# A change to a kernel

A Trainium2 kernel in raw Bass. Each change is traced through the code before it is run; then its result is given, and at the end why.

## The inputs

From the reference program:

~~~python
kernel_name = 'mk_xattn_ffn_d4_seqx_r4_e07c26'
~~~

The reference program's inputs, by name, type and shape:

~~~text
x: float32 [2, 1024, 256]
ctx_1024: float32 [2, 77, 256]
mask_BxSxS2_bk1: bool [2, 1024, 77]
mask_BxS2_bk0: bool [2, 77]
L0_xattn_Wq: float32 [16, 16, 64]
L0_xattn_bq: float32 [16, 64]
L0_xattn_Wk: float32 [16, 16, 64]
L0_xattn_bk: float32 [16, 64]
L0_xattn_Wv: float32 [16, 16, 64]
L0_xattn_bv: float32 [16, 64]
L0_xattn_Wo: float32 [256, 1024]
L0_xattn_bo: float32 [256]
L0_ffn_router_w: float32 [64, 256]
L0_ffn_w_gate: float32 [64, 256, 192]
L0_ffn_w_up: float32 [64, 256, 192]
L0_ffn_w_down: float32 [64, 192, 256]
L0_ffn_ws_gate_up: float32 [256, 384]
L0_ffn_ws_down: float32 [192, 256]
L1_xattn_Wq: float32 [256, 256]
L1_xattn_bq: float32 [256]
L1_xattn_Wk: float32 [256, 256]
L1_xattn_bk: float32 [256]
L1_xattn_Wv: float32 [256, 256]
L1_xattn_bv: float32 [256]
L1_xattn_Wo: float32 [256, 256]
L1_xattn_bo: float32 [256]
L1_ffn_wqkv: float32 [2, 256, 1536]
L1_ffn_q_scale: float32 [2, 64]
L1_ffn_k_scale: float32 [2, 64]
L1_ffn_wo: float32 [2, 512, 256]
L1_ffn_ln_g: float32 [2, 256]
L1_ffn_ln_b: float32 [2, 256]
L1_ffn_w1: float32 [2, 256, 1364]
L1_ffn_b1: float32 [2, 1364]
L1_ffn_w2: float32 [2, 682, 256]
L1_ffn_b2: float32 [2, 256]
L2_xattn_Wq: float32 [256, 256]
L2_xattn_bq: float32 [256]
L2_xattn_Wk: float32 [256, 256]
L2_xattn_bk: float32 [256]
L2_xattn_Wv: float32 [256, 256]
L2_xattn_bv: float32 [256]
L2_xattn_Wo: float32 [256, 256]
L2_xattn_bo: float32 [256]
L2_ffn_Wg: float32 [256, 8]
L2_ffn_W1: float32 [8, 256, 1024]
L2_ffn_b1: float32 [8, 1024]
L2_ffn_W2: float32 [8, 1024, 256]
L2_ffn_b2: float32 [8, 256]
L3_xattn_Wq: float32 [256, 1024]
L3_xattn_Wkv: float32 [256, 2048]
L3_xattn_Wo: float32 [1024, 256]
L3_xattn_bo: float32 [256]
L3_ffn_Wg: float32 [256, 8]
L3_ffn_bg: float32 [8]
L3_ffn_W1: float32 [8, 256, 1024]
L3_ffn_b1: float32 [8, 1024]
L3_ffn_W2: float32 [8, 1024, 256]
L3_ffn_b2: float32 [8, 256]
~~~

## The kernel

This version passes the check below. Parts that the changes do not touch are left out, as marked.

~~~python
from contextlib import ExitStack
import numpy as np
import concourse.bass as bass
from concourse import mybir
F32 = mybir.dt.float32
BF16 = mybir.dt.bfloat16
U8 = mybir.dt.uint8
U32 = mybir.dt.uint32
I32 = mybir.dt.int32
ALU = mybir.AluOpType
ACT = mybir.ActivationFunctionType
AX = mybir.AxisListType.X
P = 128
B, S, D = 2, 1024, 256
T = B * S // P
TB = S // P
J = 77
DC = D // P
# ... lines 19 to 52 left out
class Scope:
    def __init__(self, k, ctx, name):
        self.k, self.nc, self.ctx, self.name = k, k.nc, ctx, name
    def sb(self, name, shape, dt=F32):
        return self.ctx.enter_context(self.nc.sbuf_tensor(f"{self.name}_{name}", shape, dt))
    def pair(self, name, shape, dt=F32):
        return [self.sb(f"{name}{u}", shape, dt) for u in range(2)]
    def bank(self, name, width=512):
        return self.ctx.enter_context(self.nc.psum_tensor(f"{self.name}_{name}_bank", [P, width], F32))
# ... lines 62 to 65 left out
    def lasting_sems(self, name, n=2):
        return [self.k.ctx.enter_context(self.nc.semaphore(f"{self.name}_{name}{u}")) for u in range(n)]
# ... lines 68 to 106 left out
    def __init__(self, name, heads, nslot, w, parts, scale, blocks=None, mask=None):
        self.name, self.heads, self.nslot, self.w, self.parts, self.scale = name, heads, nslot, w, parts, scale
# ... lines 109 to 119 left out
class Folded:
    def __init__(self, nc, a):
        self.nrow = B * a.hj + D
        self.fold = nc.dram_tensor(f"{a.name}_dram_fold", (P, a.heads, B, DC, J), F32, kind="Internal").ap()
# ... lines 124 to 126 left out
def fold_contexts(nc, k, s, block, jobs, direct=None):
# ... lines 128 to 150 left out
    heads = [(j, h) for j in tensors for h in range(j.a.heads)]
# ... lines 152 to 319 left out
def load_x(nc, k, block, after=None):
# ... lines 321 to 325 left out
def attention(nc, k, a, d):
# ... lines 327 to 330 left out
    with ExitStack() as ctx:
        if first:
            k.folded[a.name] = Folded(nc, a)
            fold = Scope(k, ctx, a.name).sb("fold", [P, a.heads, B, DC, J])
# ... lines 335 to 341 left out
        before, k.uncombined = k.uncombined, None
# ... lines 343 to 349 left out
        if not first:
            fold = s.sb("fold", [P, a.heads, B, DC, J])
        vw = s.sb("vw", [P, B, nch, D])
        c3 = s.sb("c3", [3, B * a.hj + D], BF16)
        src = k.folded[a.name]
        fold_in, vw_in, c3_in = s.sem("foldin"), s.sem("vwin"), s.sem("c3in")
        xn, xn_t = s.pair("xn", [P, D]), s.pair("xnt", [P, DC, P])
        probs, probs_t = s.pair("probs", [P, a.hj]), s.pair("probst", [P, nch, P])
        mx, total, inv = s.pair("mx", [P, a.heads]), s.pair("total", [P, a.heads]), s.pair("inv", [P, a.heads])
        turned_ps, out_ps = s.bank("turned"), s.bank("out")
        score_ps = [s.bank(f"score{g}") for g in range(3)]
        pt_ps = [s.bank(f"pt{g}") for g in range(3)]
        quads = [range(q, min(q + 4, nch)) for q in range(0, nch, 4)]
        if a.mask:
            masked = s.sb("masked", [P, 6 * J])
            drop = s.pair("drop", [P, J], U8)
# ... lines 366 to 372 left out
        copied = s.steps("copied")
        scored = s.steps("scored", *(f"g{g}" for g in range(ngr)))
        masking = s.steps("masking", *(("mul", "add") if a.mask == "keys" else (f"g{g}" for g in range(ngr))))
        maxed = s.steps("maxed", *(f"g{g}" for g in range(ngr)))
        exped = s.steps("exped", *(f"g{g}" for g in range(ngr)))
# ... lines 378 to 382 left out
        if ahead:
# ... lines 384 to 388 left out
            routed, logged = s.steps("routed"), s.steps("logged")
        if before:
            K = before.m.top
# ... lines 392 to 401 left out
        with nc.Block() as block:
# ... lines 403 to 426 left out
            def _(dve):
# ... lines 428 to 482 left out
                def maxima(t, u):
                    dve.wait_ge(exped.sem, exped.at(t - 2, exped.names[-1]))
                    for g, (h0, h1) in enumerate(a.groups):
# ... lines 486 to 489 left out
                        nc.vector.tensor_reduce(mx[u][:, h0:h1], score_ps[g][:, 0:(h1 - h0) * J].rearrange("p (h j) -> p h j", j=J),
                                                AX, ALU.max, negate=True).then_inc(maxed.sem, 1)
                def scale(t, u):
                    dve.wait_ge(exped.sem, exped.at(t, exped.names[-1]))
# ... lines 494 to 496 left out
                    nc.vector.tensor_tensor(p3, p3, inv[u][:, :].unsqueeze(2).broadcast_to([P, a.heads, J]), ALU.mult).then_inc(scaled.sem, 1)
                def add(t, u):
                    dve.wait_ge(mixed.sem, mixed.at(t, "mixed"))
                    nc.vector.tensor_tensor(row(k.x, t), row(k.x, t), out_ps[:, 0:D], ALU.add).then_inc(added.sem, 1)
# ... lines 501 to 520 left out
                def log(t, u):
# ... lines 522 to 525 left out
                    if ahead.m.cap is None:
                        nc.vector.tensor_tensor(row(ahead.logits, t), out_ps[:, D:D + e], ahead.bias[:, :], ALU.add).then_inc(logged.sem, 1)
                    else:
                        stand_alone(dve, dve_waited)
                        nc.vector.tensor_copy(row(ahead.logits, t), out_ps[:, D:D + e]).then_inc(logged.sem, 1)
# ... lines 531 to 568 left out
            def _(act):
                for st in (copied, exped, p_copied):
                    act.sem_inc(st.sem, 2 * st.n)
                def copy_x(t, u):
                    act.wait_ge(turned.sem, turned.at(t, "turned"))
                    act.wait_ge(scored.sem, scored.at(t - 2, scored.names[-1]))
                    nc.scalar.copy(xn_t[u][:, :, :], turned_ps[:, 0:D].rearrange("p (c n) -> p c n", c=DC)).then_inc(copied.sem, 1)
                def exp(t, u):
                    act.wait_ge(p_turned.sem, p_turned.at(t - 2, p_turned.names[-1]))
                    for g, (h0, h1) in enumerate(a.groups):
                        act.wait_ge(maxed.sem, maxed.at(t, f"g{g}"))
# ... lines 580 to 582 left out
                        last.then_inc(exped.sem, 1)
# ... lines 584 to 598 left out
                def recopy(t, u):
# ... lines 600 to 602 left out
                    if ahead.m is M0:
                        nc.scalar.copy(ahead.xn_t[:, :, bass.ts(t, P)], x_t)
# ... lines 605 to 611 left out
            def _(pe):
                for st in (turned, scored, p_turned, mixed):
                    pe.sem_inc(st.sem, 2 * st.n)
                def turn(t, u):
                    pe.wait_ge(normed.sem, normed.at(t, "normed"))
                    pe.wait_ge(copied.sem, copied.at(t - 1, "copied"))
# ... lines 618 to 622 left out
                def return_x(t, u):
                    pe.wait_ge(renormed.sem, renormed.at(t, "xm"))
                    pe.wait_ge(copied.sem, last_but(copied, t, 5, "copied"))
# ... lines 626 to 629 left out
                def route_x(t, u):
# ... lines 631 to 634 left out
                    pe.wait_ge(logged.sem, logged.at(t - 1, "logged"))
                    for c in range(DC):
                        last = nc.tensor.matmul(out_ps[:, D:D + ahead.m.e], xm_t[u][:, c, :], ahead.wr[:, c, :], start=c == 0, stop=c == DC - 1)
                    last.then_inc(routed.sem, 1)
                def score(t, u):
                    pe.wait_ge(copied.sem, copied.at(t, "copied"))
                    b = t // TB
                    if isinstance(t, int) and t == 0:
                        pe.wait_ge(c3_in, 16)
                        if not first:
                            pe.wait_ge(fold_in, 16)
                    for g, (h0, h1) in enumerate(a.groups):
                        width = (h1 - h0) * J
                        pe.wait_ge(exped.sem, exped.at(t - 1, f"g{g}"))
                        nc.tensor.matmul(score_ps[g][:, 0:width], k.ones3[:, :], c3[:, bass.ds(b * a.hj + h0 * J, width)],
                                         start=True, stop=False, skip_group_check=True)
                        for c in range(DC):
                            hs = [h for h in range(h0, h1) if c in a.blocks[h]]
                            if hs:
                                last = nc.tensor.matmul(score_ps[g][:, (hs[0] - h0) * J:(hs[-1] + 1 - h0) * J].rearrange("p (h j) -> p h j", j=J),
                                                        xn_t[u][:, c, :], fold[:, hs[0]:hs[-1] + 1, bass.ds(b, 1), c, :].rearrange("p h o j -> p h (o j)"),
                                                        start=False, stop=True, skip_group_check=True)
                        last.then_inc(scored.sem, 1)
# ... lines 658 to 666 left out
                def mix(t, u):
                    b = t // TB
# ... lines 669 to 671 left out
                    if ahead and (not isinstance(t, int) or t >= 4):
                        pe.wait_ge(logged.sem, logged.at(t - 4, "logged"))
                    nc.tensor.matmul(out_ps[:, 0:D], k.ones3[:, :], c3[:, B * a.hj:], start=True, stop=False)
                    for q, cs in enumerate(quads):
                        pe.wait_ge(p_copied.sem, p_copied.at(t, f"q{q}"))
                        for c in cs:
                            n = a.chunks[c][1]
                            last = nc.tensor.matmul(out_ps[:, 0:D], probs_t[u][0:n, c, :],
# ... lines 680 to 682 left out
                if ahead:
                    for st in (returned, routed):
                        pe.sem_inc(st.sem, 2 * st.n)
                    pipeline(pe, T, *later((3, turn_p), (0, turn), (3, mix), (1, score), (5, return_x), (6, route_x)))
                else:
                    pipeline(pe, T, *later((3, turn_p), (3, mix), (1, score), (0, turn)))
# ... lines 689 to 701 left out
PROB_CHUNKS = [(c, min(P, 16 * J - c)) for c in range(0, 16 * J, P)]
HEADS_OF = [(c0 // J, (c0 + n - 1) // J + 1) for c0, n in PROB_CHUNKS]
HEAD_GROUPS = [(0, 6), (6, 12), (12, 16)]
QUADS = [range(0, 4), range(4, 8), range(8, 10)]
LH_OUT = 16 * 17
def low_rank_attention(nc, k, name, d):
    m, md = k.experts_after[name]
    E, K = m.e, m.top
# ... lines 710 to 712 left out
    with ExitStack() as ctx:
        old, old_runs = begin_stage(k)
        s = Scope(k, ctx, name)
        fold, values = s.sb("fold", [P, 16, B, J]), s.sb("values", [P, B, len(PROB_CHUNKS), 51])
        drop, masked = s.sb("drop", [P, T, J], U8), s.sb("masked", [P, 6 * J])
        c3, none3, bo3 = s.sb("c3", [3, 16 * B * J], BF16), s.sb("none3", [3, LH_OUT], BF16), s.sb("bo3", [3, D], BF16)
# ... lines 719 to 726 left out
        before16, sofar = s.sb("before16", [P, P], BF16), s.pair("sofar", [P, E])
        xn, xn_t = s.pair("xn", [P, D]), s.pair("xnt", [P, DC, P])
        probs, probs_t = s.pair("probs", [P, HJ]), s.pair("probst", [P, len(PROB_CHUNKS), P])
        mx, inv, o, o_t = s.pair("mx", [P, 16]), s.pair("inv", [P, 16]), s.pair("o", [P, D]), s.pair("ot", [P, DC, P])
        st6, mv, ve, rstd = s.pair("st", [P, 6]), s.pair("mv", [P, 2]), s.pair("ve", [P, 1]), s.pair("rstd", [P, 1])
        idx, idxf = s.pair("idx", [P, 8], U32), s.pair("idxf", [P, K])
        onehot, picked = s.pair("onehot", [P, K, E]), s.sb("picked", [P, K, E])
        chosen = s.pair("chosen", [P, E], BF16)
        slotf, over = s.sb("slotf", [P, K]), s.sb("over", [P, K])
        shifted, exped_top, sum_top, inv_top, kept = (s.sb(n, [P, T, K]) for n in ("shifted", "expedtop", "sumtop", "invtop", "kept"))
        turned_ps, out_ps = s.bank("turned"), s.bank("out")
        score_ps = [s.bank(f"score{g}") for g in range(3)]
# ... lines 739 to 745 left out
        normed, turned, copied, scored = s.sem("normed"), s.sem("turned"), s.sem("copied"), s.sem("scored")
        masking, maxed, exped = s.sem("masking"), s.sem("maxed"), s.sem("exped")
        p_turned, p_copied, valued, inverted, unloaded = s.sem("pturned"), s.sem("pcopied"), s.sem("valued"), s.sem("inverted"), s.sem("unloaded")
        o_turned, o_copied, y_made, added = s.sem("oturned"), s.sem("ocopied"), s.sem("ymade"), s.sem("added")
        restat, powered, renormed, returned, recopied = (s.sem(n) for n in ("restat", "powered", "renormed", "returned", "recopied"))
        routed, logged, ranked, summed, counted, picking, placed = (s.sem(n) for n in ("routed", "logged", "ranked", "summed", "counted", "picking", "placed"))
# ... lines 752 to 757 stand in the diff
            @block.sync
            def _(sp):
                for n0, n1 in old_runs:
                    sp.sem_clear(range(n0, n1))
                sp.dma_start(wk[:, :, :], d["wk"]).then_inc(loaded, 16)
# ... lines 763 to 770 left out
                sp.dma_start(drop[:, :, :], d["mask"].rearrange("(t p) j -> p t j", p=P)).then_inc(mask_in, 16)
# ... lines 772 to 777 left out
                sp.dma_start(c3[:, :], parts_dram.rearrange("i h n -> i (h n)")).then_inc(parts_in, 16)
                sp.dma_start(bo3[:, :], bo_dram).then_inc(parts_in, 16)
            @block.gpsimd
            def _(pool):
# ... lines 782 to 789 left out
                def power(t):
                    pool.wait_ge(restat, 3 * (t + 1))
                    nc.gpsimd.tensor_tensor(rstd[t % 2][:, :], ve[t % 2][:, :], k.minus_half[:, 0:1], ALU.pow).then_inc(powered, 1)
                def scatter(t):
                    pool.wait_ge(placed, t + 1)
                    for i in range(K):
# ... lines 796 to 806 stand in the diff
                nc.vector.memset(none3[:, :], 0.0)
                nc.vector.tensor_copy(before16[:, :], k.before[:, :])
                nc.vector.memset(sofar[0][:, :], 0.0).then_inc(rows_copied, 1)
                dve.wait_ge(rows_made, 1)
                nc.vector.tensor_copy(crow[0][:, :], out_ps[0:16, 0:B * J]).then_inc(rows_copied, 1)
                step = 0
# ... lines 813 to 824 left out
                nc.vector.tensor_tensor(brow[0][:, :], bo[:, :], out_ps[0:1, D:2 * D], ALU.add).then_inc(rows_copied, 1)
# ... lines 826 to 841 left out
                nc.vector.tensor_copy(k.mean[:, :], k.mv[:, :, 0]).then_inc(chain, 1)
                dve.wait_ge(chain, T + 3)
                dve.wait_ge(rooted, 1)
                dve.wait_ge(mask_in, 16)
                def norm(t):
                    if t >= 2:
# ... lines 848 to 863 stand in the diff
                    nc.vector.reciprocal(inv[t % 2][:, :], o_ps[:, :, 16]).then_inc(inverted, 1)
                    dve.wait_ge(inverted, T + t + 1)
                    if t >= 2:
                        dve.wait_ge(o_turned, t - 1)
                    nc.vector.tensor_tensor(o[t % 2][:, :].rearrange("p (h e) -> p h e", e=16), o_ps[:, :, 0:16],
                                            inv[t % 2][:, :].unsqueeze(2).broadcast_to([P, 16, 16]), ALU.mult).then_inc(unloaded, 1)
# ... lines 870 to 884 left out
                def log(t):
                    dve.wait_ge(routed, t + 1)
                    nc.vector.tensor_copy(ahead.logits[:, t, :], out_ps[:, LH_OUT:LH_OUT + E]).then_inc(logged, 1)
                def rank(t):
                    n = 5 * t
                    dve.wait_ge(logged, t + 1)
# ... lines 891 to 896 left out
                    nc.vector.tensor_tensor(onehot[t % 2][:, :, :], k.iota[:, 0:E].unsqueeze(1).broadcast_to([P, K, E]),
                                            idxf[t % 2][:, :].unsqueeze(2).broadcast_to([P, K, E]), ALU.is_equal).then_inc(ranked, 1)
                    dve.wait_ge(ranked, n + 4)
                    if t >= 1:
                        dve.wait_ge(counted, t)
                        dve.wait_ge(summed, t)
# ... lines 903 to 913 stand in the diff
                    nc.vector.tensor_scalar(over[:, :], ahead.pos[:, t, :], float(m.cap), NOWHERE, ALU.is_ge, ALU.mult).then_inc(picking, 1)
                    nc.vector.scalar_tensor_tensor(slotf[:, :], idxf[t % 2][:, :], float(m.stride), ahead.pos[:, t, :],
                                                   ALU.mult, ALU.add).then_inc(picking, 1)
# ... lines 917 to 938 stand in the diff
                nc.vector.tensor_scalar(kept[:, :, :], ahead.pos[:, :, :], float(m.cap), None, ALU.is_lt).then_inc(chain, 1)
                dve.wait_ge(exped, NG * T + 1)
                nc.vector.tensor_reduce(sum_top[:, :, 0], exped_top[:, :, :], AX, ALU.add).then_inc(chain, 1)
                dve.wait_ge(chain, T + 6)
                nc.vector.reciprocal(inv_top[:, :, 0], sum_top[:, :, 0]).then_inc(chain, 1)
                nc.vector.tensor_tensor(exped_top[:, :, :], exped_top[:, :, :], kept[:, :, :], ALU.mult).then_inc(chain, 1)
                dve.wait_ge(chain, T + 8)
                nc.vector.tensor_tensor(ahead.weights[:, :, :], exped_top[:, :, :], inv_top[:, :, 0:1].broadcast_to([P, T, K]), ALU.mult).then_inc(chain, 1)
                dve.wait_ge(chain, T + 9)
            @block.scalar
            def _(act):
# ... lines 950 to 952 left out
                for i in range(8):
                    act.wait_ge(kt_made, i + 1)
                    nc.scalar.activation(kt[:, i, :], score_ps[i % 3][:, 0:B * J], ACT.Identity, bias=bks[:, i:i + 1], scale=1 / 8).then_inc(kt_copied, 1)
                for h in range(16):
                    act.wait_ge(fold_made, h + 1)
                    nc.scalar.copy(fold[:, h, :, :].rearrange("p b j -> p (b j)"), pt_ps[h % 3][:, 0:B * J]).then_inc(fold_copied, 1)
                def copy_x(t):
                    act.wait_ge(turned, t + 1)
                    if t >= 2:
                        act.wait_ge(scored, NG * (t - 1))
                    nc.scalar.copy(xn_t[t % 2][:, :, :], turned_ps[:, 0:D].rearrange("p (c n) -> p c n", c=DC)).then_inc(copied, 1)
                def exp(t):
                    if t >= 2:
                        act.wait_ge(p_turned, 3 * (t - 1))
                    for g, (h0, h1) in enumerate(HEAD_GROUPS):
                        act.wait_ge(maxed, NG * t + g + 1)
                        for h in range(h0, h1):
                            last = nc.scalar.activation(probs[t % 2][:, h * J:(h + 1) * J], score_ps[g][:, (h - h0) * J:(h - h0 + 1) * J], ACT.Exp,
                                                        bias=mx[t % 2][:, h:h + 1])
                        last.then_inc(exped, 1)
# ... lines 973 to 989 left out
                def recopy(t):
                    act.wait_ge(returned, t + 1)
                    nc.scalar.copy(ahead.xn_t[:, :, t * P:(t + 1) * P], turned_ps[:, 0:D].rearrange("p (c n) -> p c n", c=DC)).then_inc(recopied, 1)
# ... lines 993 to 1004 left out
                nc.scalar.activation(exped_top[:, :, :], shifted[:, :, :], ACT.Exp).then_inc(exped, 1)
            @block.tensor
            def _(pe):
                pe.wait_ge(loaded, 64)
                for i in range(8):
# ... lines 1010 to 1012 left out
                    nc.tensor.matmul(score_ps[i % 3][:, 0:B * J], wk[r0:r0 + 32, c, :], k.ctx_t[r0:r0 + 32, c, :], start=True, stop=True).then_inc(kt_made, 1)
                pe.wait_ge(kt_copied, 8)
                for i in range(8):
                    last = nc.tensor.matmul(out_ps[0:16, 0:B * J], bq[:, i, :], kt[:, i, :], start=i == 0, stop=i == 7)
# ... lines 1017 to 1024 left out
                for i in range(8):
                    last = nc.tensor.matmul(out_ps[0:1, D:2 * D], bv[:, i:i + 1], wo[:, i, :], start=i == 0, stop=i == 7)
# ... lines 1027 to 1036 left out
                def turn(t):
                    pe.wait_ge(normed, t + 1)
                    if t >= 6:
                        pe.wait_ge(recopied, t - 5)
                    elif t >= 5:
                        pe.wait_ge(o_copied, t - 4)
                    elif t >= 1:
                        pe.wait_ge(copied, t)
# ... lines 1045 to 1064 stand in the diff
                        if t >= 1:
                            pe.wait_ge(p_copied, 3 * (t - 1) + q + 1)
                        if q == 2 and t >= 2:
                            pe.wait_ge(added, t - 1)
                        for c in cs:
                            c0, n = PROB_CHUNKS[c]
                            last = nc.tensor.transpose(pt_ps[q][0:n, (c - cs[0]) * P:(c - cs[0] + 1) * P], probs[t % 2][:, c0:c0 + n], k.ident[:, :])
                        last.then_inc(p_turned, 1)
                def value(t):
                    b = t // TB
                    if t >= 1:
# ... lines 1076 to 1083 stand in the diff
                        for c in cs:
                            (c0, n), (h0, h1) = PROB_CHUNKS[c], HEADS_OF[c]
                            last = nc.tensor.matmul(out_ps[:, 17 * h0:17 * h1], probs_t[t % 2][0:n, c, :], values[0:n, b, c, 0:17 * (h1 - h0)],
                                                    start=False, stop=True, skip_group_check=True)
                    last.then_inc(valued, 1)
                def turn_o(t):
                    pe.wait_ge(unloaded, t + 1)
                    pe.wait_ge(copied, min(t + 4, T - 1) + 1)
# ... lines 1092 to 1096 left out
                def project(t):
                    pe.wait_ge(o_copied, t + 1)
                    pe.wait_ge(p_copied, 3 * min(t + 1, T - 1) + 3)
                    if t >= 1:
                        pe.wait_ge(added, t)
                    nc.tensor.matmul(pt_ps[2][:, D:2 * D], k.ones3[:, :], bo3[:, :], start=True, stop=False)
                    for c in range(DC):
                        last = nc.tensor.matmul(pt_ps[2][:, D:2 * D], o_t[t % 2][:, c, :], wp[:, c, :], start=False, stop=c == DC - 1)
                    last.then_inc(y_made, 1)
# ... lines 1106 to 1109 left out
                        pe.wait_ge(recopied, t)
                    for c in range(DC):
                        last = nc.tensor.transpose(turned_ps[:, c * P:(c + 1) * P], ahead.rows[t % R][:, c * P:(c + 1) * P], k.ident[:, :])
                    last.then_inc(returned, 1)
                def count(t):
# ... lines 1115 to 1127 stand in the diff
                    if t >= 1:
                        pe.wait_ge(logged, t)
                    for c in range(DC):
                        last = nc.tensor.matmul(out_ps[:, LH_OUT:LH_OUT + E], ahead.xn_t[:, c, t * P:(t + 1) * P], ahead.wr[:, c, :],
                                                start=c == 0, stop=c == DC - 1, skip_group_check=True)
                    last.then_inc(routed, 1)
                for step in range(T + 8):
                    if step < T:
                        turn(step)
                    if 0 <= step - 3 < T:
                        turn_p(step - 3)
                    if 0 <= step - 4 < T:
# ... lines 1140 to 1155 stand in the diff
    E, K, G = m.e, m.top, m.group
    groups = T // G
    F = m.hidden
    HC, HP = 2, F // 2
    N = G * P
    with ExitStack() as ctx:
        s = Scope(k, ctx, m.name + "r")
        lg, pr = r.ahead.logits, s.sb("pr", [P, G, E])
        mx, tot, inv = s.sb("mx", [P, G]), s.sb("tot", [P, G]), s.sb("inv", [P, G])
        top, idx, idxf = s.sb("top", [P, G, 8]), s.sb("idx", [P, G, 8], U32), s.sb("idxf", [P, G, K])
        onehot, picked = s.sb("onehot", [P, G, K, E]), s.sb("picked", [P, G, K, E])
        mask, cum = s.pair("mask", [P, G, E]), s.pair("cum", [P, G + 1, E])
        pos, over, kept, slotf = (s.sb(n, [P, G, K]) for n in ("pos", "over", "kept", "slotf"))
        tsum, tmax, tinv, wk = s.sb("tsum", [P, G]), s.sb("tmax", [P, G]), s.sb("tinv", [P, G]), s.sb("wk", [P, G, K])
        y_ps, pos_ps = [s.bank("y0"), s.bank("y1")], s.bank("pos")
# ... lines 1171 to 1179 left out
        shifted, exped = s.steps("shifted", "max", "sub"), s.steps("exped")
        ranked = s.steps("ranked", "sum", "inv", "prob", "top", "idx", "idxf", "onehot", "mask", *(f"cum{j}" for j in range(G)))
        counted = s.steps("counted")
        placed = s.steps("placed", "picked", "pos", "tsum", "tmax", "tinv", "wk", "kept", "over", "slotf", "slot", "rows", "slots", "weights")
        gu_made, gated, hidden, y_made, added = (s.steps(n) for n in ("gumade", "gated", "hidden", "ymade", "added"))
        def per_e(ap):
            return ap.rearrange("p g k -> p (g k)").unsqueeze(2).broadcast_to([P, G * K, E])
        with nc.Block() as block:
            @block.sync
            def _(sp):
# ... lines 1190 to 1194 left out
                if m is not M0:
                    for e in range(E):
                        sp.dma_start(r.w2[:, e, :, :], d["w2"][e].rearrange("(c p) f -> p c f", p=P)).then_inc(r.w_in, 16)
            @block.gpsimd
            def _(pool):
# ... lines 1200 to 1202 left out
                def scatter(c, u):
                    pool.wait_ge(placed.sem, placed.at(c, "rows"))
                    stand_alone(pool, pool_waited)
                    for j in range(G):
                        for i in range(K):
                            nc.gpsimd.indirect_dma_start(r.xbuf[:, :], bass.IndirectOffsetOnAxis(slot[u][:, j, i:i + 1], 0), xs[u][:, j, :], None,
                                                         bounds_check=m.rows - 1, oob_is_err=False).then_inc(scattered[u], 16)
                pipeline(pool, groups, (0, scatter))
# ... lines 1211 to 1213 left out
            def _(dve):
                for st in (shifted, ranked, placed, hidden, added):
# ... lines 1216 to 1218 left out
                def rank(c, u):
# ... lines 1220 to 1222 left out
                    nc.vector.tensor_reduce(mx[:, :], lgc, AX, ALU.max).then_inc(shifted.sem, 1)
                    dve.wait_ge(shifted.sem, shifted.at(c, "max"))
                    nc.vector.tensor_tensor(lgc, lgc, mx[:, :].unsqueeze(2).broadcast_to([P, G, E]), ALU.subtract).then_inc(shifted.sem, 1)
                    dve.wait_ge(exped.sem, exped.at(c, "exped"))
                    nc.vector.tensor_reduce(tot[:, :], pr[:, :, :], AX, ALU.add).then_inc(ranked.sem, 1)
# ... lines 1228 to 1230 left out
                    nc.vector.tensor_tensor(pr[:, :, :], pr[:, :, :], inv[:, :].unsqueeze(2).broadcast_to([P, G, E]), ALU.mult).then_inc(ranked.sem, 1)
# ... lines 1232 to 1244 left out
                    nc.vector.tensor_tensor(onehot[:, :, :, :].rearrange("p g k e -> p (g k) e"),
                                            r.iota[:, 0:E].unsqueeze(1).broadcast_to([P, G * K, E]), per_e(idxf[:, :, :]), ALU.is_equal).then_inc(ranked.sem, 1)
                    done("onehot")
                    nc.vector.tensor_reduce(mask[u][:, :, :], onehot[:, :, :, :].rearrange("p g k e -> p g e k"), AX, ALU.add).then_inc(ranked.sem, 1)
                    done("mask")
                    dve.wait_ge(counted.sem, counted.at(c - 1, "counted"))
# ... lines 1251 to 1254 left out
                def place(c, u):
                    def done(name):
                        dve.wait_ge(placed.sem, placed.at(c, name))
                    dve.wait_ge(counted.sem, counted.at(c, "counted"))
                    for j in range(G):
                        last = nc.vector.tensor_tensor(picked[:, j, :, :], onehot[:, j, :, :],
                                                       pos_ps[:, j * E:(j + 1) * E].unsqueeze(1).broadcast_to([P, K, E]), ALU.mult)
                    last.then_inc(placed.sem, 1)
                    done("picked")
                    nc.vector.tensor_reduce(pos[:, :, :].rearrange("p g k -> p (g k)"), picked[:, :, :, :].rearrange("p g k e -> p (g k) e"),
                                            AX, ALU.add).then_inc(placed.sem, 1)
                    nc.vector.tensor_reduce(tsum[:, :], top[:, :, 0:K], AX, ALU.add).then_inc(placed.sem, 1)
                    done("tsum")
                    nc.vector.tensor_scalar(tmax[:, :], tsum[:, :], TOP_EPS, None, ALU.max).then_inc(placed.sem, 1)
                    done("tmax")
                    nc.vector.reciprocal(tinv[:, :], tmax[:, :]).then_inc(placed.sem, 1)
                    done("tinv")
                    nc.vector.tensor_tensor(wk[:, :, :], top[:, :, 0:K], tinv[:, :].unsqueeze(2).broadcast_to([P, G, K]), ALU.mult).then_inc(placed.sem, 1)
                    cap = float(m.cap or B * S + 1)
                    nc.vector.tensor_scalar(kept[:, :, :], pos[:, :, :], cap, None, ALU.is_lt).then_inc(placed.sem, 1)
                    nc.vector.tensor_scalar(over[:, :, :], pos[:, :, :], cap, NOWHERE, ALU.is_ge, ALU.mult).then_inc(placed.sem, 1)
                    done("over")
                    nc.vector.scalar_tensor_tensor(slotf[:, :, :], idxf[:, :, :], float(m.stride), pos[:, :, :],
                                                   ALU.mult, ALU.add).then_inc(placed.sem, 1)
                    done("slotf")
                    if m.cap is None:
                        nc.vector.tensor_copy(r.idxf[:, bass.ts(c, G), :], idxf[:, :, :]).then_inc(placed.sem, 1)
                        nc.vector.tensor_copy(r.pos[:, bass.ts(c, G), :], pos[:, :, :]).then_inc(placed.sem, 2)
                    else:
                        reuse(dve, scattered, c, u, G * K)
                        nc.vector.tensor_tensor(slot[u][:, :, :], slotf[:, :, :], over[:, :, :], ALU.add).then_inc(placed.sem, 1)
                        for j in range(G):
                            last = nc.vector.tensor_scalar(xs[u][:, j, :], row(k.x, c * G + j), col(k.mean, c * G + j), col(k.rstd, c * G + j),
                                                           ALU.subtract, ALU.mult)
                        last.then_inc(placed.sem, 1)
                        done("slot")
                        nc.vector.tensor_copy(r.slots[:, bass.ts(c, G), :], slot[u][:, :, :]).then_inc(placed.sem, 1)
                    nc.vector.tensor_tensor(r.weights[:, bass.ts(c, G), :], wk[:, :, :], kept[:, :, :], ALU.mult).then_inc(placed.sem, 1)
# ... lines 1293 to 1303 left out
                if shared:
                    pipeline(dve, groups, (0, rank), (0, place), (1, hide), (1, add), peel=2)
                else:
                    pipeline(dve, groups, (0, rank), (0, place), peel=2)
                dve.wait_ge(placed.sem, placed.at(groups - 1, "weights"))
            @block.scalar
            def _(act):
                for st in (exped, gated):
                    act.sem_inc(st.sem, 2 * st.n)
                def exp(c, u):
                    act.wait_ge(shifted.sem, shifted.at(c, "sub"))
                    act.wait_ge(ranked.sem, ranked.at(c - 1, "idx"))
                    nc.scalar.activation(pr[:, :, :], lg[:, bass.ts(c, G), :], ACT.Exp).then_inc(exped.sem, 1)
# ... lines 1317 to 1322 left out
            def _(pe):
# ... lines 1324 to 1333 left out
                def count(c, u):
                    pe.wait_ge(ranked.sem, ranked.at(c, f"cum{G - 1}"))
                    pe.wait_ge(placed.sem, placed.at(c - 1, "picked"))
                    nc.tensor.matmul(pos_ps[:, 0:G * E], r.before[:, :], mask[u][:, :, :].rearrange("p g e -> p (g e)"), start=True, stop=False)
                    nc.tensor.matmul(pos_ps[:, 0:G * E], r.ones[:, :], cum[u][:, 0:G, :].rearrange("p g e -> p (g e)"), start=False, stop=True).then_inc(counted.sem, 1)
# ... lines 1339 to 1350 left out
                else:
                    pipeline(pe, groups, (0, count))
                    if m.cap is None:
                        pe.wait_ge(placed.sem, placed.at(groups - 1, "picked"))
                        nc.tensor.matmul(pos_ps[:, 0:E], r.ones[:, :], cum[groups % 2][:, 0, :], start=True, stop=True).then_inc(r.totals, 1)
# ... lines 1356 to 1358 left out
def lay_out_slots(nc, k, m, r, pos_ps, scattered):
    E, K = m.e, m.top
    with ExitStack() as ctx:
# ... lines 1362 to 1365 left out
        onehot = s.sb("onehot", [P, T * K, E])
# ... lines 1367 to 1369 left out
        chain, normed, copied = s.sem("chain"), s.steps("normed"), s.steps("copied")
        with nc.Block() as block:
            @block.vector
            def _(dve):
# ... lines 1374 to 1401 left out
                def prepare(t, u):
# ... lines 1403 to 1405 left out
                    nc.vector.tensor_copy(slot[u][:, :], row(r.slots, t)).then_inc(copied.sem, 1)
                pipeline(dve, T, (0, prepare), peel=2)
            @block.gpsimd
            def _(pool):
                pool.wait_ge(r.zeroed, 16 * r.nzero)
                def scatter(t, u):
                    pool.wait_ge(normed.sem, normed.at(t, "normed"))
                    pool.wait_ge(copied.sem, copied.at(t, "copied"))
                    stand_alone(pool, pool_waited)
                    for i in range(K):
                        nc.gpsimd.indirect_dma_start(r.xbuf[:, :], bass.IndirectOffsetOnAxis(slot[u][:, i:i + 1], 0), xs[u][:, :], None,
                                                     bounds_check=m.rows - 1, oob_is_err=False).then_inc(scattered[u], 16)
# ... lines 1418 to 1420 left out
def narrow_experts(nc, k, m, d, r):
# ... lines 1422 to 1424 left out
    NX, NG, ND = 4, 4, 6
    with ExitStack() as ctx:
# ... lines 1427 to 1444 left out
        turned, copied, gu_made = s.sem("turned"), s.sem("copied"), s.sem("gumade")
# ... lines 1446 to 1616 left out
def wide_experts(nc, k, m, d, r):
    HC, R = m.hidden // P, m.tile
    with ExitStack() as ctx:
# ... lines 1620 to 1626 left out
        turned, copied, w1_copied = s.steps("turned"), s.steps("copied"), s.steps("w1copied")
# ... lines 1628 to 1656 left out
                    pe.wait_ge(copied.sem, copied.at(t - 2, "copied"))
# ... lines 1658 to 1661 left out
                    pe.wait_ge(copied.sem, copied.at(t, "copied"))
# ... lines 1663 to 1715 left out
def combine(nc, k, m, r, jobs):
    K = m.top
    G = 8 // K
    with ExitStack() as ctx:
# ... lines 1720 to 1724 left out
        copied = s.steps("copied")
# ... lines 1726 to 1730 left out
                    pool.wait_ge(copied.sem, copied.at(g, "copied"))
# ... lines 1732 to 1785 left out
        r.iota, r.before, r.ones = k.iota, k.before, k.ones
# ... lines 1787 to 1812 left out
LH, LD = 8, 64
# ... lines 1814 to 1823 left out
    here, before = t + (t // TB + 1), t + t // TB
# ... lines 1825 to 1827 left out
def local_attention(nc, k, d, l, y_in, y_out, lo):
    with ExitStack() as ctx:
# ... lines 1830 to 1838 left out
        mx, nb, total, inv = s.pair("mx", [P, LH]), s.pair("nb", [P, LH]), s.pair("total", [P, LH]), s.pair("inv", [P, LH])
        probs, probs_t = s.pair("probs", [P, LH, 2 * P]), s.pair("probst", [P, LH, 2, P])
        o, o_t = s.pair("o", [P, INNER]), s.pair("ot", [P, 4, P])
        score_ps = [s.bank(f"score{j}") for j in range(4)]
        q_ps, k_ps, v_ps, c_ps = s.bank("q"), s.bank("k"), s.bank("v"), s.bank("c")
        loaded, ready, h_in = s.sem("loaded"), s.sem("ready"), s.sems("hin")
        turned, copied = s.steps("turned"), s.steps("copied")
# ... lines 1846 to 1850 left out
        scored = s.steps("scored", *"0123")
        maxed = s.steps("maxed", *(f"{w}{j}" for j in range(4) for w in ("max", "bias")))
        exped = s.steps("exped", *"0123")
# ... lines 1854 to 1857 left out
        with nc.Block() as block:
# ... lines 1859 to 1987 left out
            def _(pe):
# ... lines 1989 to 1998 left out
                def project(t, u):
                    pe.wait_ge(copied.sem, copied.at(t, "copied"))
                    for i, ps in enumerate((q_ps, k_ps, v_ps)):
                        if i < 2:
                            pe.wait_ge(qk_copied.sem, qk_copied.at(t - 1, "qk"[i]))
                        else:
                            pe.wait_ge(added.sem, added.at(t - 2, "added"))
                        for c in range(DC):
                            last = nc.tensor.matmul(ps[:, :], h_t[u][:, c, :], wqkv[:, c, i * INNER:(i + 1) * INNER],
                                                    start=c == 0, stop=c == DC - 1)
                        last.then_inc(projected.sem, 1)
# ... lines 2010 to 2017 left out
                def score(t, u):
                    pe.wait_ge(qk_copied.sem, qk_copied.at(t, "k"))
                    first = 1 - (t % TB + (TB - 1)) // TB
                    for j in range(4):
                        pe.wait_ge(p_copied.sem, p_copied.at(t - 1, f"{j}"))
                        nc.tensor.matmul(score_ps[j][:, :], lo.ident16[:, :], lo.shut[:, bass.ts(first, 1), :].rearrange("p o n -> p (o n)"),
                                         start=True, stop=False, skip_group_check=True)
                    for j0 in (0, 2):
                        for i in range(2):
                            for j in (j0, j0 + 1):
                                hh = SCORE_BANKS[j][i]
                                p0 = LD * (hh % 2)
                                for w, kt in enumerate((k_t[1 - u], k_t[u])):
                                    c0 = i * 2 * P + w * P
                                    last = nc.tensor.matmul(score_ps[j][:, c0:c0 + P], q_t[u][p0:p0 + LD, hh // 2, :], kt[p0:p0 + LD, hh // 2, :],
                                                            start=False, stop=True, skip_group_check=True)
                                if i == 1:
                                    last.then_inc(scored.sem, 1)
# ... lines 2036 to 2045 left out
                    pe.wait_ge(copied.sem, copied.at(t + 1, "copied") if not isinstance(t, int) or t + 1 < T else copied.at(t, "copied"))
# ... lines 2047 to 2065 left out
def local_feed_forward(nc, k, d, l, y_in, y_out, lo):
    with ExitStack() as ctx:
# ... lines 2068 to 2083 left out
        powered, turned, copied = s.steps("powered"), s.steps("turned"), s.steps("copied")
# ... lines 2085 to 2214 left out
                    pe.wait_ge(copied.sem, copied.at(t - 2, "copied"))
# ... lines 2216 to 2221 left out
                        pe.wait_ge(copied.sem, copied.at(4 * g + 3, "copied"))
# ... lines 2223 to 2328 left out
    before, here = np.where(i > j, SHUT, 0.0), np.where(i < j, SHUT, 0.0)
# ... lines 2330 to 2344 left out
        k.ones3 = s.sb("ones3", [3, P], BF16)
        k.ctx_t = s.sb("ctxt", [P, DC, B * J])
        k.folded = {}
        k.iota, k.before, k.ones = s.sb("iota", [P, 64]), s.sb("before", [P, P]), s.sb("ones", [P, P])
# ... lines 2349 to 2417 left out
def context_rows(ctx):
    out = np.zeros((P, B, len(PROB_CHUNKS), 3, 17), ctx.dtype)
    heads = ctx.reshape(B, J, 16, 16)
# ... lines 2421 to 2505 left out
~~~

## The check

Each version is built for the chip and then run in the instruction-level simulator with its race detector on. The run must end, and the outputs must be finite and agree with the reference within bounds. A version can fail by a data race, a semaphore race, a deadlock, NaN or inf, wrong values, a read of memory that it has not written, or a refusal by the build. The simulator fills memory that was never written with NaN and refuses most reads of bytes that still belong to an earlier tile. The race detector takes semaphore waits and drains, with what follows from them, as order. Queue order serves between TensorE's matmuls and transposes, except in the row-tile case below; on another engine it does not order a compute instruction's write after an earlier compute instruction's read, whatever the distance. It also counts as data races, when nothing orders them, two engines on one PSUM bank and 32-partition quadrant, reads included; two matmuls from different row tiles of one tiling mode into one bank and quadrant; and two Pool instructions in which different Q7 cores both read or both write the same 16 partitions, the cores being counted from each operand's start partition. A wait on an engine's compute instruction covers its earlier compute instructions. Most reads of SBUF or PSUM bytes last written under another tensor's name are refused, padding included.

## Change 1, to the kernel above

~~~diff
--- before.py
+++ after.py
@@ -752,6 +752,7 @@
         parts_dram = nc.dram_tensor(f"{name}_dram_parts", (3, 16, B * J), BF16, kind="Internal").ap()
         bo_dram = nc.dram_tensor(f"{name}_dram_bo", (3, D), BF16, kind="Internal").ap()
         NG = 3
+        pos_ps = score_ps[2][:, 448:448 + E]
         def heads(ps, h0, h1):
             return ps[:, 0:(h1 - h0) * J].rearrange("p (h j) -> p h j", j=J)
         with nc.Block() as block:
@@ -796,11 +797,11 @@
                         nc.gpsimd.indirect_dma_start(k.slot_buffers[m.name][0][:, :], bass.IndirectOffsetOnAxis(ahead.slots[:, t, i:i + 1], 0),
                                                      ahead.rows[t % R][:, :], None,
                                                      bounds_check=m.rows - 1, oob_is_err=False).then_inc(ahead.scattered[t % R], 16)
-                for step in range(4, T + 8):
+                for step in range(4, T + 9):
                     if 0 <= step - 4 < T:
                         power(step - 4)
-                    if 0 <= step - 7 < T:
-                        scatter(step - 7)
+                    if 0 <= step - 8 < T:
+                        scatter(step - 8)
             @block.vector
             def _(dve):
                 nc.vector.memset(masked[:, :], MASKED).then_inc(chain, 1)
@@ -848,16 +849,15 @@
                         dve.wait_ge(turned, t - 1)
                     nc.vector.tensor_scalar(xn[t % 2][:, :], k.x[:, t, :], k.mean[:, t:t + 1], k.rstd[:, t:t + 1],
                                             ALU.subtract, ALU.mult).then_inc(normed, 1)
-                def mask_and_max(t):
-                    for g, (h0, h1) in enumerate(HEAD_GROUPS):
-                        dve.wait_ge(scored, NG * t + g + 1)
-                        nc.vector.copy_predicated(heads(score_ps[g], h0, h1), drop[:, t, :].unsqueeze(1).broadcast_to([P, h1 - h0, J]),
-                                                  masked[:, 0:(h1 - h0) * J].rearrange("p (h j) -> p h j", j=J)).then_inc(masking, 1)
+                def mask_and_max(t, g):
+                    h0, h1 = HEAD_GROUPS[g]
+                    dve.wait_ge(scored, NG * t + g + 1)
+                    nc.vector.copy_predicated(heads(score_ps[g], h0, h1), drop[:, t, :].unsqueeze(1).broadcast_to([P, h1 - h0, J]),
+                                              masked[:, 0:(h1 - h0) * J].rearrange("p (h j) -> p h j", j=J)).then_inc(masking, 1)
                     if t >= 2:
                         dve.wait_ge(exped, NG * (t - 1))
-                    for g, (h0, h1) in enumerate(HEAD_GROUPS):
-                        dve.wait_ge(masking, NG * t + g + 1)
-                        nc.vector.tensor_reduce(mx[t % 2][:, h0:h1], heads(score_ps[g], h0, h1), AX, ALU.max, negate=True).then_inc(maxed, 1)
+                    dve.wait_ge(masking, NG * t + g + 1)
+                    nc.vector.tensor_reduce(mx[t % 2][:, h0:h1], heads(score_ps[g], h0, h1), AX, ALU.max, negate=True).then_inc(maxed, 1)
                 def unload(t):
                     o_ps = out_ps[:, 0:LH_OUT].rearrange("p (h e) -> p h e", e=17)
                     dve.wait_ge(valued, t + 1)
@@ -903,11 +903,12 @@
                     nc.vector.tensor_reduce(chosen[t % 2][:, :], onehot[t % 2][:, :, :].rearrange("p k e -> p e k"), AX, ALU.max).then_inc(ranked, 1)
                     dve.wait_ge(ranked, n + 5)
                     nc.vector.tensor_tensor(sofar[1 - t % 2][:, :], sofar[t % 2][:, :], chosen[t % 2][:, :], ALU.add).then_inc(summed, 1)
+                def pick(t):
+                    dve.wait_ge(counted, t + 1)
+                    dve.wait_ge(scored, NG * (min(t + 6, T - 1) + 1))
+                    nc.vector.tensor_tensor(picked[:, :, :], onehot[t % 2][:, :, :], pos_ps.unsqueeze(1).broadcast_to([P, K, E]), ALU.mult).then_inc(picking, 1)
                 def place(t):
                     n = 4 * t
-                    dve.wait_ge(counted, t + 1)
-                    nc.vector.tensor_tensor(picked[:, :, :], onehot[t % 2][:, :, :],
-                                            out_ps[:, LH_OUT + E:LH_OUT + 2 * E].unsqueeze(1).broadcast_to([P, K, E]), ALU.mult).then_inc(picking, 1)
                     dve.wait_ge(picking, n + 1)
                     nc.vector.tensor_reduce(ahead.pos[:, t, :], picked[:, :, :], AX, ALU.add).then_inc(picking, 1)
                     dve.wait_ge(picking, n + 2)
@@ -917,22 +918,26 @@
                     dve.wait_ge(picking, n + 4)
                     nc.vector.tensor_tensor(ahead.slots[:, t, :], slotf[:, :], over[:, :], ALU.add).then_inc(placed, 1)
                 norm(0)
-                for step in range(T + 8):
+                for step in range(T + 9):
                     if 0 <= step - 2 < T:
-                        mask_and_max(step - 2)
+                        mask_and_max(step - 2, 0)
+                        mask_and_max(step - 2, 1)
+                    if 0 <= step - 8 < T:
+                        pick(step - 8)
+                    if 0 <= step - 2 < T:
+                        mask_and_max(step - 2, 2)
                     if step + 1 < T:
                         norm(step + 1)
                     if 0 <= step - 5 < T:
                         renorm(step - 5)
+                    if 0 <= step - 8 < T:
+                        place(step - 8)
                     if 0 <= step - 3 < T:
                         unload(step - 3)
                     if 0 <= step - 4 < T:
                         add(step - 4)
                     if 0 <= step - 6 < T:
                         log(step - 6)
-                    if 0 <= step - 7 < T:
-                        place(step - 7)
-                    if 0 <= step - 6 < T:
                         rank(step - 6)
                 top = ahead.top[:, :, 0:K]
                 nc.vector.tensor_tensor(shifted[:, :, :], top, ahead.top[:, :, 0:1].broadcast_to([P, T, K]), ALU.subtract).then_inc(chain, 1)
@@ -1045,20 +1050,20 @@
                     for c in range(DC):
                         last = nc.tensor.transpose(turned_ps[:, c * P:(c + 1) * P], xn[t % 2][:, c * P:(c + 1) * P], k.ident[:, :])
                     last.then_inc(turned, 1)
-                def score(t):
-                    b = t // TB
-                    pe.wait_ge(copied, t + 1)
-                    for g, (h0, h1) in enumerate(HEAD_GROUPS):
-                        if t >= 1:
-                            pe.wait_ge(exped, NG * (t - 1) + g + 1)
-                        nc.tensor.matmul(heads(score_ps[g], h0, h1), k.ones3[:, :],
-                                         c3[:, :].rearrange("i (h b j) -> i h b j", h=16, b=B)[:, h0:h1, b, :], start=True, stop=False, skip_group_check=True)
-                        for c in range(DC):
-                            hs = [h for h in range(h0, h1) if h // 8 == c]
-                            if hs:
-                                last = nc.tensor.matmul(heads(score_ps[g], h0, h1)[:, hs[0] - h0:hs[-1] + 1 - h0, :], xn_t[t % 2][:, c, :],
-                                                        fold[:, hs[0]:hs[-1] + 1, b, :], start=False, stop=True, skip_group_check=True)
-                        last.then_inc(scored, 1)
+                def score(t, g):
+                    b, (h0, h1) = t // TB, HEAD_GROUPS[g]
+                    if g == 0:
+                        pe.wait_ge(copied, t + 1)
+                    if t >= 1:
+                        pe.wait_ge(exped, NG * (t - 1) + g + 1)
+                    nc.tensor.matmul(heads(score_ps[g], h0, h1), k.ones3[:, :],
+                                     c3[:, :].rearrange("i (h b j) -> i h b j", h=16, b=B)[:, h0:h1, b, :], start=True, stop=False, skip_group_check=True)
+                    for c in range(DC):
+                        hs = [h for h in range(h0, h1) if h // 8 == c]
+                        if hs:
+                            last = nc.tensor.matmul(heads(score_ps[g], h0, h1)[:, hs[0] - h0:hs[-1] + 1 - h0, :], xn_t[t % 2][:, c, :],
+                                                    fold[:, hs[0]:hs[-1] + 1, b, :], start=False, stop=True, skip_group_check=True)
+                    last.then_inc(scored, 1)
                 def turn_p(t):
                     for q, cs in enumerate(QUADS):
                         pe.wait_ge(exped, NG * t + (2 if q == 0 else 3))
@@ -1076,8 +1081,6 @@
                         pe.wait_ge(unloaded, t)
                     if t >= 4:
                         pe.wait_ge(logged, t - 3)
-                    if t >= 5:
-                        pe.wait_ge(placed, t - 4)
                     nc.tensor.matmul(out_ps[:, 0:LH_OUT], k.ones3[:, :], none3[:, :], start=True, stop=False, skip_group_check=True)
                     for q, cs in enumerate(QUADS):
                         pe.wait_ge(p_copied, 3 * t + q + 1)
@@ -1115,13 +1118,10 @@
                     pe.wait_ge(ranked, 5 * (t + 1))
                     if t >= 1:
                         pe.wait_ge(summed, t)
-                    pe.wait_ge(unloaded, min(t + 4, T - 1) + 1)
-                    pe.wait_ge(logged, t + 1)
-                    if t >= 1:
-                        pe.wait_ge(placed, t)
-                    at = out_ps[:, LH_OUT + E:LH_OUT + 2 * E]
-                    nc.tensor.matmul(at, before16[:, :], chosen[t % 2][:, :], start=True, stop=False, skip_group_check=True)
-                    nc.tensor.matmul(at, k.ones[:, :], sofar[t % 2][:, :], start=False, stop=True, skip_group_check=True).then_inc(counted, 1)
+                        pe.wait_ge(picking, 4 * (t - 1) + 1)
+                    pe.wait_ge(exped, NG * (min(t + 5, T - 1) + 1))
+                    nc.tensor.matmul(pos_ps, before16[:, :], chosen[t % 2][:, :], start=True, stop=False, skip_group_check=True)
+                    nc.tensor.matmul(pos_ps, k.ones[:, :], sofar[t % 2][:, :], start=False, stop=True, skip_group_check=True).then_inc(counted, 1)
                 def route_x(t):
                     pe.wait_ge(recopied, t + 1)
                     pe.wait_ge(unloaded, min(t + 3, T - 1) + 1)
@@ -1140,16 +1140,19 @@
                         turn_o(step - 4)
                     if 0 <= step - 3 < T:
                         value(step - 3)
+                    if 0 <= step - 4 < T:
+                        project(step - 4)
                     if 0 <= step - 5 < T:
                         return_x(step - 5)
-                    if 0 <= step - 4 < T:
-                        project(step - 4)
-                    if 0 <= step - 7 < T:
-                        count(step - 7)
                     if 0 <= step - 6 < T:
                         route_x(step - 6)
                     if 0 <= step - 1 < T:
-                        score(step - 1)
+                        score(step - 1, 0)
+                        score(step - 1, 1)
+                    if 0 <= step - 7 < T:
+                        count(step - 7)
+                    if 0 <= step - 1 < T:
+                        score(step - 1, 2)
         old.close()
 def route(nc, k, m, d, r):
     shared = m is M0
~~~

### Trace

**Step 1. The hunks.**
- `pos_ps = score_ps[2][:, 448:448 + E]`: the position product gets a region in score bank 2.
- Pool loop: `range(4, T + 9)`, and `scatter(step - 8)` where it was `step - 7`.
- `mask_and_max(t, g)`: one group per call, semaphores `scored`, `masking`, `exped`, `maxed`.
- `pick(t)` split off `place(t)`: waits `counted`, `scored`; reads `pos_ps`, `onehot`; writes `picked`.
- DVE loop: T + 9 steps; pick between groups 1 and 2, place after renorm at step t + 8, log and rank under one `if`.
- `score(t, g)`: one group per call, `copied` waited only for g 0.
- `value`: the wait on `placed` is removed.
- `count`: waits on `unloaded`, `logged`, `placed` removed; waits on `picking`, `exped` added; output `pos_ps`.
- PE loop: `project` before `return_x`; `count` between score groups 1 and 2.

**Step 2. Does the region fit and stay clear?** T = 2·1024/128 = 16. Group 2 is heads 12 to 16, so scores use columns 0:308 of 512. The preparation uses `0:B * J`, columns 0:154. `k.iota` is [P, 64] and `k.iota[:, 0:E]` is read, so E ≤ 64 and 448 + E ≤ 512. No overlap. The operand stays a PSUM fp32 output for TensorE, and `pick` has one PSUM input beside SBUF `onehot`, which is legal.

**Step 3. Does `start=True` damage a group?** The Trainium skill's PSUM page says a first matmul clears the written-bits of the whole bank on its quadrants, not the data. PE order at step t+7 is score(t+6,0), score(t+6,1), count(t), score(t+6,2). Both matmuls of count are adjacent, and score group 2's opening and accumulating matmuls are adjacent too. Score(t+6,2) then clears the bits of `pos_ps`, but its values remain, and nothing accumulates there later. The old scores of tile t+5 are destroyed only in bits, and are consumed anyway (step 4).

**Step 4. Can bank 2 be touched by two engines at once?** Count(0), step 7: `pe.wait_ge(exped, NG * (min(t + 5, T - 1) + 1))` is 18, so exp(5) is finished, and with it the masking and maxima of tile 5. Mask(6,2) waits `scored` 21, which follows count(0) on PE. Pick(0), DVE step 8, waits `counted` 1 and `scored` 21: score(6,2), the last PE write into the bank, is complete. Exp(6,2) waits `maxed` 21, produced after pick(0) on DVE. Score(7,2) waits `exped` 21, hence after pick(0). Count(1) waits 21 and `picking` 1.

Middle, t = 7: count at step 14 waits `exped` 39 (tile 12), pick(7) waits `scored` 42, exp(13,2) follows pick(7). Same shape.

Tail, t = 9: count waits 45, score(15,2) follows it, pick(9) waits 48. Count(10) at step 17 waits `exped` 48; afterwards no scores touch the bank. Count(11) waits `picking` 41, pick(10). Count(15) runs at step 22, inside `range(T + 8)`. No conflict.

**Step 5. Removing `placed` from count: are `over`, `slotf` and `picked` still ordered on DVE?** Queue order does not order a write after a read here. Before, count waited `placed` t and DVE waited `counted`, ordering the addition of t-1 before the new `over`. Now place(t) starts with `dve.wait_ge(picking, n + 1)`, met by pick(t), a DVE instruction behind the addition of t-1. A wait on an engine's compute instruction covers its earlier compute instructions, so even place(15) after place(14), with no rank between, is ordered. `picked` is rewritten by pick(t) after place(t-1) waited `picking` for its reduce. Good in every trip.

**Step 6. Are `onehot[t % 2]` and `idxf[t % 2]` overwritten early?** Pick(0) and place(0) are at step 8, as is rank(2), using the same slot. Order is pick, place, log(2), rank(2). Rank first waits `logged` 3, an increment of a DVE instruction after place(0). Reads are finished.

`chosen` and `sofar`: rank(t) still waits `counted` t before writing; count(t) waits `ranked` 5(t+1) and `summed` t. Both directions hold.

**Step 7. Deadlock around count.** Rank(t) at DVE step t+6 needs count(t-1), PE step t+6. That count needs exp(t+4), whose maxima are early in DVE step t+6; rank(t-1), step t+5; and pick(t-2), early in step t+6. Pick(t-2) needs count(t-2) and score(t+4,2), both PE step t+5. On PE, count(t-1) sits behind score(t+5,0) and (t+5,1), which need `copied` and exp(t+4) g0, g1. Log(t) needs route_x(t), before count at PE step t+6. No cycle in the printed lines. First trips hold too: DVE step 2 masks with no count pending.

**Step 8. Maxima per group.** Group g waits `scored` 3t+g+1 and `masking` 3t+g+1; the `exped` wait for t-2 protects `mx`. For t=2 it is 3, exp(0). Exp on a finished group is in another bank from DVE's next group. Group 2 of `score` inherits the `copied` wait from group 0 on the same queue.

**Step 9. `value` and `out_ps`.** Counting no longer writes `out_ps`. Value(t) still waits `unloaded` t and `logged` t-3, covering log(t-4), whose product is from PE step t+2, before value at t+3. Route_x waits `unloaded` of min(t+3, 15)+1 and `logged` t for its own bank use. The removed wait protected only the moved region.

**Step 10. `project` before `return_x`.** Project(s-4) needs `o_copied` s-3. Could ACT be stuck in recopy(s-5), waiting for return_x? Turn(t≥6) waits `recopied` t-5 alone as the latest user of `turned_ps`, while turn(5) waits `o_copied` 1; so the transposed bank goes turn, turn_o, return_x, which puts copying o ahead of recopy. The ACT loop itself is left out. `p_copied` up to tile s-3 was already waited for by value(s-3). `added` s-4 comes from DVE step s-1. pt bank 2 is thus free of readers.

**Step 11. The later scatter and the ring `rows[t % R]`.** Renorm(t+R) is at step t+R+5 and precedes place in its step. Place(t) is at step t+8. If renorm waits for the scatter, R = 3 would put place(t) behind renorm(t+3) at step t+8, a cycle; R = 4 puts renorm at t+9, after it. Pool likewise with R = 4: scatter(t) at step t+8 follows power(t+4), whose statistics are made in add(t+4) at DVE step t+8. R and renorm's body are left out, so this remains a risk and not a finding. Last trip: place(15) at step 23, scatter(15) at Pool step 23, both inside T + 9.

**Step 12. End of stage.** `kept` reads `ahead.pos`, waited by `picking` n+2 in place(15). The `exped` value 49 is unaffected. Later `chain` waits cover the last `placed`.

**Step 13. Weighing.** No printed line leads to a fault. The riskiest new access is `pick` reading bank 2 beside scores; `dve.wait_ge(scored, NG * (min(t + 6, T - 1) + 1))` closes it against PE, and group 2's `maxed` coming after pick closes it against ACT. The main doubt is a deadlock should R be 3. The forecast is a pass.

Verdict before the run: it passes the check (chance of passing: 83 in 100).

### Result

The version passed the check.

## Why change 1 passed

A near version failed with a data race:

~~~text
PsumBankConflict: PSUM bank conflict (core 0): DVE READ(a0_score2_bank) and the earlier PE WRITE(a0_score2_bank) both use PSUM bank 4, partitions 0-31, and nothing orders them: the earlier instruction is PE instruction #249 and engine DVE is only synchronized with PE instructions through #248.
Prior Instruction I-2595 :  PE Matmult wait:S[a0_exped]>=18 out=[dt.float32@a0_score2_bank_set:[[512, 128], [1, 308]]] in=[dt.bfloat16@a0_c3_set+1848:[[2464, 3], [154, 4], [1, 77]], dt.bfloat16@all_ones3_set:[[128, 3], [1, 128]]] start_tensor_calc=True stop_tensor_calc=False tile_size=(32, 128) tile_position=(0, 0) 
[cut]
~~~

From that version to this one:

~~~diff
--- before.py
+++ after.py
@@ -906,4 +906,5 @@
                 def pick(t):
                     dve.wait_ge(counted, t + 1)
+                    dve.wait_ge(scored, NG * (min(t + 6, T - 1) + 1))
                     nc.vector.tensor_tensor(picked[:, :, :], onehot[t % 2][:, :, :], pos_ps.unsqueeze(1).broadcast_to([P, K, E]), ALU.mult).then_inc(picking, 1)
                 def place(t):
~~~

The easiest place to break is `pos_ps = score_ps[2][:, 448:448 + E]`. The counts now share a bank with group 2's scores, and DVE reads them while PE has `score(t+6, 2)` queued right after `count(t)`. `dve.wait_ge(counted, t + 1)` covers PE only through count's second matmul. The line that keeps it right is `dve.wait_ge(scored, NG * (min(t + 6, T - 1) + 1))`. For t = 0 it asks for 21, so all of score(6, 2) is finished.

The near version lacks only that line. Its message shows a PE matmul writing 308 columns from `ones3` and `c3`, waiting `exped` >= 18. That is score(6, 2)'s opening matmul, since 3·5 + 2 + 1 = 18. DVE is synchronized through #248, likely count(0)'s last matmul, and the write is #249. The reading DVE instruction is not named; it is likely pick(0).

The columns are disjoint, but the deciding rule goes by bank and 32-partition quadrant. The check states it, and so does the Trainium skill's page on PSUM.

ACT stays out: exp(5) is finished before count(0), and exp(6, 2) waits `maxed` 21, which follows pick(0) on DVE. PE's next writes wait for exp(6, 2): score(7, 2) and count(1) both wait `exped` 21.

On a chip. No chip run of this version is shown, and a pass in the simulator leaves that open.

The trace in hindsight. The forecast was right. Step 4 decided it: it put score(6, 2) after count(0) on PE and closed pick(0) with `scored` 21, the very wait whose absence fails in the near version. Recounted, its values 18, 21, 39, 42, 45, 48 and 41 hold, as does the cycle search of step 7. Step 11 rested on left-out lines (R, renorm's body, where the statistics are made) and step 10 partly on the unseen ACT loop. The pass settles the doubt about a deadlock with R = 3: no such cycle exists in this build. It does not reveal R.

To carry over. When a matmul result moves into spare columns of a PSUM bank that another product uses, check that its reader waits not only for the matmul that made the result but also for every later queued write to that bank and quadrant that is not itself held back until after the read.
